# Graph layer with mean neighbour aggregation, ReLU, residual and layer normalisation

A Trainium2 kernel in raw Bass, and a series of changes to it. Each change is traced through the code, then its result is given.

After a prologue that splits the product of `x` and `B` into three bf16 parts in `x3_dram` and ranks the edges, a flag selects a fast or a general path. The fast path handles Q = 25 groups of up to 512 nodes in RUNS = 16 runs each: PE gathers rows from `xwin` into `slot` by one-hot matmuls, ACT copies them to `xg`, and PE adds them into the accumulators by a second one-hot matmul. Pool fetches the remaining rows by indirect DMA, and DVE builds the one-hot operands. For each finished group DVE takes sums and counts, applies the layer and normalises into `O`, with ACT supplying the square root, while SP loads `brow`, `x4` and `base4` and stores `O`. Two-deep buffers are indexed by `q % 2`, and explicit semaphores such as `aggregated`, `xg_ready`, `normed` and `stored` order the engines.

## The inputs

The reference program's inputs, by name, type and shape:

~~~text
x: float32 [12500, 128]
src: int32 [200000]
dst: int32 [200000]
L0_gnn_W_lin: float32 [128, 128]
L0_gnn_b_lin: float32 [128]
L0_gnn_W_msg: float32 [128, 128]
L0_gnn_b_msg: float32 [128]
L0_gnn_W_upd: float32 [256, 128]
L0_gnn_b_upd: float32 [128]
~~~

## The kernel

This version passes the check below. Parts that the changes do not touch are left out, as marked.

~~~python
from contextlib import ExitStack
import math
import numpy as np
import concourse.bass as bass
from concourse import mybir
P = 128
def gnn_program(nc, x, src, dst, w_lin, b_lin, w_msg, b_msg, w_upd, b_upd, out):
    f32, f16, bf16 = mybir.dt.float32, mybir.dt.float16, mybir.dt.bfloat16
    i32, u32 = mybir.dt.int32, mybir.dt.uint32
    ALU, ACT, AX = mybir.AluOpType, mybir.ActivationFunctionType, mybir.AxisListType
    N, F = x.shape
    E = src.shape[0]
    C, EC, EP, T = 80, 2500, 125, 20
    assert C * EC == E and EP * T == EC
    U = C // 2
    TP = T // 2
    CS = 20
    NS = C // CS
    ENDS = [10, 20, 30, 37, 40]
    NSL = len(ENDS)
    SLABS = [(2 * a, 2 * b) for a, b in zip([0] + ENDS, ENDS)]
    assert ENDS[-1] == U and all(b - a <= CS for a, b in SLABS)
    H = 100
    Q = H // 4
    SL = 32
    LEV, RAR = 3, 3
    NSP, DEEP = LEV + RAR, 8 - LEV
    ROTS, STEP = 32, 5
    EPS = 1e-5
    F3 = 3 * F
    FG = F3 + 2
    CP = 64
    CD = C - CP
    RUNS = CP // 4
    def n_win(c):
        return math.ceil((4.356 * c + 5.35) / SL) if c < CP else 12
    RUN_WIN = [n_win(4 * g + 3) for g in range(RUNS)]
    NK = max(RUN_WIN)
    WIN_AT = [sum(RUN_WIN[:g]) for g in range(RUNS + 1)]
    NWIN = WIN_AT[RUNS]
    FIRST_RUN = [min(g for g in range(RUNS) if RUN_WIN[g] > k) for k in range(NK)]
    HOT_AT = [sum(RUNS - f for f in FIRST_RUN[:k]) for k in range(NK)]
    assert RUN_WIN == sorted(RUN_WIN) and all(n_win(4 * g) > 0 for g in range(RUNS))
    def hot_at(g, k):
        return HOT_AT[k] + g - FIRST_RUN[k]
    LISTS = [4 if b > CP else 3 for _, b in SLABS]
    DMA_SLAB = LISTS.index(4)
    LISTS_TO = [sum(LISTS[:k]) for k in range(NSL + 1)]
    NROWS = sum(a < CP for a, _ in SLABS)
    XB, XJ = 25, 4
    XR = N - (XB - 1) * P * XJ
    XRP = XR // XJ
    assert XRP * XJ == XR and 0 < XRP <= P
    PAD = 3 * P
    x3_dram = nc.dram_tensor("x3", [N + PAD, F3], bf16, kind="Internal").ap()
    base_dram = nc.dram_tensor("base", [N, F], f32, kind="Internal").ap()
    rows_dram = nc.dram_tensor("rows", [H, 4, RUNS, SL], f16, kind="Internal").ap()
    FA = F + 4
    NA = Q * 4 * P
    f_acc = nc.dram_tensor("f_acc", [NA, FA], f32, kind="Internal").ap()
    ctx = ExitStack()
    with ctx:
        def sb(name, shape, dt):
            return ctx.enter_context(nc.sbuf_tensor(name, shape, dt))
        def ps(name, shape, dt=f32):
            return ctx.enter_context(nc.psum_tensor(name, shape, dt))
        def sem(name):
            return ctx.enter_context(nc.semaphore(name))
        WIN_BYTES = NWIN * F3 * 2
        AREA_BYTES = 117248 + 2048
        big = sb("big", [P, (WIN_BYTES + AREA_BYTES) // 4], f32)
        def shaped(flat, text, /, **sizes):
            return flat.rearrange(text, **sizes)
        def size(dt):
            return 2 if dt in (f16, bf16) else 4
        class Area:
            def __init__(self, at, end):
                self.at, self.end = at, end
            def take(self, n, dt):
                bytes_ = (n * size(dt) + 31) // 32 * 32
                a = big[:, self.at // 4:(self.at + bytes_) // 4]
                self.at += bytes_
                assert self.at <= self.end, (self.at, self.end)
                return (a if dt == f32 else a.bitcast(dt))[:, 0:n]
# ... lines 85 to 103 left out
        OH = [shaped(one_a.take(2 * T * H, f16), "p (a h j) -> p a h j", h=H, j=2) for _ in range(4)]
        OHSV = [shaped(one_a.take(2 * T * 2 * SL, f16), "p (a v n j) -> p a v n j", v=2, n=SL, j=2) for _ in range(2)]
        one_b = one_a
        Qf = one_b.take(2 * T * H, f16)
        OHS = shaped(one_b.take(2 * T * SL, f16), "p (a n j) -> p a n j", n=SL, j=2)
# ... lines 109 to 125 left out
        NB, NW_, NL, NX, ND = 2, 2, 4, 4, CD // 2
        NLD = 4
        W = [shaped(two.take(NWIN * P, bf16), "p (w n) -> p w n", n=P) for _ in range(NW_)]
        brow = [shaped(two.take(RUNS * P, f16), "p (h g n) -> p g h n", h=4, n=SL) for _ in range(NB)]
        L = [shaped(two.take(8 * P, bf16), "p (b a n j) -> p b a n j", b=2, a=2, j=2) for _ in range(NL)]
# ... lines 131 to 138 left out
        S = shaped(two.take(4 * F, f32), "p (h f) -> p h f", h=4)
        x4 = [shaped(two.take(4 * F, f32), "p (h f) -> p h f", h=4) for _ in range(2)]
        base4 = [shaped(two.take(4 * F, f32), "p (h f) -> p h f", h=4) for _ in range(2)]
        Y = shaped(two.take(4 * F, f32), "p (h f) -> p h f", h=4)
        O = [shaped(two.take(4 * F, f32), "p (h f) -> p h f", h=4) for _ in range(2)]
# ... lines 144 to 182 left out
        AB = sb("AB", [P, 4, F], f32)
# ... lines 184 to 198 left out
        acc = [accs[:, h, :] for h in range(4)]
        slot = [ps(f"slot{i}", [P, 2, 512]) for i in range(2)]
        NH = 5
        Q_ps = [acc[2 + b][0:EP, 0:T * NH * 2] for b in range(2)]
        R_ps = [acc[b][0:EP, 0:2 * H] for b in range(2)]
        T_ps = [acc[2 + b][0:H, 0:4 * SL] for b in range(2)]
        names = ("dst_rows_loaded weights_loaded pads_stored tables_set consts_set iota_cast low_spread low_turned low_ready "
                 "flag_ready flag_summed flag_known rows_ready wT_made wT_taken w_made w_taken dve_made edges_ready "
                 "x_turned xT_taken base_made base_taken constant_added hi_cast r1_made mid_cast lo_made OH_ready R_made R_taken Q_made Q_added ranks_taken route_ready T_made T_taken decoded lo_ready lo_laid lo_taken dm_ready sv_made spills_ready "
                 "rows_stored wins_loaded numbers_ready rare_ready rare_loaded W_ready L_ready Ld_ready Lsp_ready xg_ready ones_set "
                 "half_added aggregated dma_added spilled counts_taken sums_taken counts_turned S_read S_turned var_ready std_ready normed "
                 "f_pads f_zeroed f_loaded f_gathered f_eq_ready f_made f_rows_ready f_added f_fin_loaded f_S_ready f_turned f_taken "
                 "f_h_made f_var_ready f_std_ready f_normed f_stored f_last_set f_going").split()
        s = {n: sem("s_" + n) for n in names}
        edges_loaded = [sem(f"s_edges_loaded{i}") for i in range(NS)]
        x_loaded = [sem(f"s_x_loaded{i}") for i in range(2)]
        base_stored = [sem(f"s_base_stored{i}") for i in range(2)]
        base4_loaded = [sem(f"s_base4_loaded{i}") for i in range(2)]
        x3_stored = [sem(f"s_x3_stored{i}") for i in range(2)]
        brow_loaded = [sem(f"s_brow_loaded{i}") for i in range(NB)]
        x4_loaded = [sem(f"s_x4_loaded{i}") for i in range(2)]
        pair_loaded = [sem(f"s_pair_loaded{i}") for i in range(ND)]
        spill_loaded = [sem(f"s_spill_loaded{v}") for v in range(LEV)]
        stored = [sem(f"s_stored{i}") for i in range(2)]
        gathered = [sem(f"s_gathered{lane}") for lane in range(4)]
        ORDER = [g for a in range(RUNS // 2) for g in (a + RUNS // 2, a)]
        LAYER, ROOT, NORM = 7, 11, 12
        def l_of(R, i):
            return L[R // 2 % NL][:, R % 2, i // 2, :, i % 2]
        FIRST_ADD = 3
        PAIR_RUNS, SPILL_RUNS = [4, 6, 8, 10, 11, 13, 15, 17], [5, 7, 9, 12, 14, 16]
        assert len(PAIR_RUNS) == ND and len(SPILL_RUNS) == NSP
        GATHERS = []
        for r in range(RUNS + 2):
            if r in SPILL_RUNS and SPILL_RUNS.index(r) < LEV:
                GATHERS.append(("spill", SPILL_RUNS.index(r)))
            if r in PAIR_RUNS:
                GATHERS += [("chunk", 2 * PAIR_RUNS.index(r)), ("chunk", 2 * PAIR_RUNS.index(r) + 1)]
        PAIR_NODES, WIN_FROM = [2, 5, 8, 11], 5
        RARE_AFTER = GATHERS.index(("chunk", 8))
        def by_quad(flat, k):
            n = SLABS[k][1] - SLABS[k][0]
            return flat[:, 0:Q * n].rearrange("p (q c) -> p q c", c=n)
        def lists_of(k):
            places = [by_quad(slot[z][:, j, :], k) for z, j in ((0, 0), (0, 1), (1, 0), (1, 1))]
            return places[0:2] + places[2:3] * (LISTS[k] - 3) + places[3:4]
        def xb_rows(b):
            return (P if b < XB - 1 else XRP)
        def two_chunks(a, u):
            return a[0:EP, 2 * u:2 * u + 2, :].rearrange("p c (a j) -> p (c a) j", j=2)
        def bc(a, n):
            return a.unsqueeze(2).to_broadcast([a.shape[0], a.shape[1], n])
        block = ctx.enter_context(nc.Block())
        @block.sync
        def _(sp):
# ... lines 254 to 262 left out
            def load_x(b):
                if b >= 2:
                    sp.wait_ge(s["x_turned"], b - 1)
                n = xb_rows(b)
                sp.dma_start(x_blk[b % 2][0:n, :], x[b * P * XJ:b * P * XJ + n * XJ, :]
                             .rearrange("(p j) f -> p (j f)", j=XJ)).then_inc(x_loaded[b % 2], 16)
            def store_x3(b):
                sp.wait_ge(s["lo_made"], b + 1)
                n = xb_rows(b)
                sp.dma_start(x3_dram[b * P * XJ:b * P * XJ + n * XJ, :].rearrange("(p j) f -> p j f", j=XJ),
                             x3_blk[b % 2][0:n, :, :]).then_inc(x3_stored[b % 2], 16)
            def store_base(b):
                sp.wait_ge(s["base_taken"], b + 1)
                n = xb_rows(b)
                sp.dma_start(base_dram[b * P * XJ:b * P * XJ + n * XJ, :].rearrange("(p j) f -> p (j f)", j=XJ),
                             base_blk[b % 2][0:n, :]).then_inc(base_stored[b % 2], 16)
# ... lines 279 to 292 left out
                sp.wait_ge(base_stored[k], 16 * ((XB + 1 - k) // 2))
            sp.wait_ge(s["edges_ready"], 2)
            def load_window(c):
                g, lane, n = c // 4, c % 4, n_win(c)
                low = sp.value_load(low_i[0:1, c:c + 1], min_val=0, max_val=N - 1)
                sp.dma_start(xwin[lane * SL:(lane + 1) * SL, WIN_AT[g]:WIN_AT[g] + n, :],
                             x3_dram[bass.ds(low, n * SL), :].rearrange("(k p) f -> p k f", p=SL)).then_inc(s["wins_loaded"], 16)
            for c in range(CP):
                load_window(c)
            def load_brow(q, lane):
                rows = rows_dram[q * 4:q * 4 + 4, lane, :, :].rearrange("h g n -> h (g n)").unsqueeze(0).to_broadcast([SL, 4, RUNS * SL])
                sp.dma_start(brow[q % NB][lane * SL:(lane + 1) * SL, :, :, :].rearrange("p g h n -> p h (g n)"), rows).then_inc(brow_loaded[q % NB], 16)
            sp.wait_ge(s["T_made"], U)
            sp.wait_ge(s["rows_stored"], 16 * NROWS)
            for lane in range(4):
                load_brow(0, lane)
            sp.wait_ge(s["flag_known"], 1)
            flag = sp.value_load(flag_i[0:1, 0:1], min_val=0, max_val=1)
            def fast():
                sp.wait_ge(s["lo_taken"], LISTS_TO[NSL])
                def halves(q, half, of):
                    if q < Q - 1:
                        at = (q * 4 + 2 * half) * P
                        return slice(0, P), slice(2 * half, 2 * half + 2), of[at:at + 2 * P, :].rearrange("(h p) f -> p h f", p=P)
                    n = (N - q * 4 * P) // P
                    at = (q * 4 + half * n) * P
                    end = at + n * P if half == 0 else N
                    if half == 0:
                        return slice(0, P), slice(0, n), of[at:end, :].rearrange("(h p) f -> p h f", p=P)
                    return slice(0, end - at), slice(n, n + 1), of[at:end, :].unsqueeze(1)
                def load_half(to, of, done, q, half):
                    if q >= 2:
                        sp.wait_ge(s["normed"], q - 1)
                    rows, hs, there = halves(q, half, of)
                    sp.dma_start(to[q % 2][rows, hs, :], there).then_inc(done[q % 2], 16)
                def store_half(q, half):
                    sp.wait_ge(s["normed"], q + 1)
                    rows, hs, there = halves(q, half, out)
                    sp.dma_start(there, O[q % 2][rows, hs, :]).then_inc(stored[q % 2], 16)
                def at_run(q, r):
                    sp.wait_ge(s["aggregated"], q * RUNS + r)
                sp.wait_ge(s["W_ready"], 1)
                load_brow(1, 0)
                load_brow(1, 1)
                at_run(0, 1)
                load_brow(1, 2)
                load_brow(1, 3)
                for q in range(Q):
                    for half, r in ((0, 2), (1, 3)):
                        at_run(q, r)
                        load_half(x4, x, x4_loaded, q, half)
                    for half, r in ((0, 5), (1, 6)):
                        at_run(q, r)
                        load_half(base4, base_dram, base4_loaded, q, half)
                    for lane in range(4):
                        if q + 2 < Q:
                            at_run(q, 8 + lane)
                            sp.wait_ge(s["W_ready"], q + 1)
                            load_brow(q + 2, lane)
                    for half, r in ((0, 13), (1, 15)):
                        if q > 0:
                            at_run(q, r)
                            store_half(q - 1, half)
                store_half(Q - 1, 0)
                store_half(Q - 1, 1)
                sp.wait_ge(stored[0], 32 * ((Q + 1) // 2))
                sp.wait_ge(stored[1], 32 * (Q // 2))
            def general():
                sp.wait_ge(s["f_pads"], 4)
                for k in range(NA // (10 * P)):
                    sp.dma_start(f_acc[k * 10 * P:(k + 1) * 10 * P, :].rearrange("(a p) f -> p a f", p=P),
                                 f_zero.unsqueeze(1).to_broadcast([P, 10, FA])).then_inc(s["f_zeroed"], 16)
                def load_tile(i, at, n):
                    sp.dma_start(f_srcc[0:n, :], src[bass.ds(at, n)].rearrange("(p a) -> p a", a=1)).then_inc(s["f_loaded"], 16)
                    sp.dma_start(f_dstc[0:n, :], dst[bass.ds(at, n)].rearrange("(p a) -> p a", a=1)).then_inc(s["f_loaded"], 16)
                    sp.dma_start(f_srcb[:, 0:n], src[bass.ds(at, n)].unsqueeze(0).to_broadcast([P, n])).then_inc(s["f_loaded"], 16)
                load_tile(0, 0, P)
                with sp.Fori(1, E // P) as i:
                    sp.wait_ge(s["f_added"], i * 16)
                    sp.sem_inc(s["f_going"], 1)
                    load_tile(i, i * P, P)
                sp.wait_ge(s["f_last_set"], 3)
                load_tile(E // P, E // P * P, E % P)
                sp.wait_ge(s["f_added"], 16 * (E // P + 1))
                def finish(n, rows):
                    sp.wait_ge(s["f_normed"], n + 1)
                    sp.sem_inc(s["f_going"], 1)
                    sp.dma_start(f_s[:, :], f_acc[bass.ds(n * P, P), :]).then_inc(s["f_fin_loaded"], 16)
                    sp.dma_start(f_x[0:rows, :], x[bass.ds(n * P, rows), :]).then_inc(s["f_fin_loaded"], 16)
                    sp.wait_ge(s["f_normed"], n + 2)
                    sp.sem_inc(s["f_going"], 1)
                    sp.dma_start(out[bass.ds(n * P, rows), :], f_o[0:rows, :]).then_inc(s["f_stored"], 16)
                    sp.wait_ge(s["f_stored"], n * 16 + 16)
                    sp.sem_inc(s["f_going"], 1)
                with sp.Fori(0, N // P) as n:
                    finish(n, P)
                finish(N // P, N % P)
# ... lines 390 to 394 left out
        def _(act):
# ... lines 396 to 408 left out
            def cast_mid(b):
                act.wait_ge(s["r1_made"], b + 1)
                n = xb_rows(b)
                act.activation(x3_blk[b % 2][0:n, :, F:2 * F], r1_blk[0:n, :].rearrange("p (j f) -> p j f", f=F),
                               ACT.Copy).then_inc(s["mid_cast"], 1)
            def take_R(u):
                act.wait_ge(s["R_made"], u + 1)
                if u >= 2:
                    act.wait_ge(s["Q_made"], u - 1)
                act.activation(R16[u % 2][0:EP, :, :, :].rearrange("p k h j -> p (k h) j"), bc(R_ps[u % 2], 2), ACT.Copy).then_inc(s["R_taken"], 1)
            def take_T(u):
# ... lines 420 to 423 left out
                at = 2 * u - SLABS[k][0]
                act.activation(T_sl[k % 2][0:H, at:at + 2, :, :].rearrange("p c v n -> p (c v n)"), T_ps[u % 2], ACT.Copy).then_inc(s["T_taken"], 1)
            def keep_slab(k):
                c0, c1 = SLABS[k]
                if c0 < CP:
                    act.wait_ge(s["dm_ready"], k + 1)
                    n = min(c1, CP) - c0
                    act.dma_start(rows_dram[:, :, c0 // 4:(c0 + n) // 4, :].rearrange("h i g n -> h i (g n)"),
                                  dm16[0:H, 0:n, :].rearrange("h (i g) n -> h i (g n)", i=4)).then_inc(s["rows_stored"], 16)
                if k > 0:
                    act.wait_ge(s["sv_made"], k)
                to = [by_quad(los_f, k), by_quad(dsp_f, k)] + [by_quad(dm_f, k)] * (LISTS[k] - 3) + [col_lo[:, :, c0:c1]]
                for n, of in enumerate(lists_of(k)):
                    act.wait_ge(s["lo_laid"], LISTS_TO[k] + n + 1)
                    if n == 2 and k > DMA_SLAB:
                        act.wait_ge(s["numbers_ready"], k - DMA_SLAB)
                    act.activation(to[n], of, ACT.Copy).then_inc(s["lo_taken"], 1)
            def take_xT(b):
                act.wait_ge(s["x_turned"], b + 1)
                if b > 0:
                    act.wait_ge(s["base_made"], b)
                act.activation(xT_blk, slot[0][:, 0, :], ACT.Copy).then_inc(s["xT_taken"], 1)
            def take_base(b):
                act.wait_ge(s["base_made"], b + 1)
                if b >= 2:
                    act.wait_ge(base_stored[b % 2], 16 * (b // 2))
                n = xb_rows(b)
                act.activation(base_blk[b % 2][0:n, :], slot[1][0:n, 0, :], ACT.Copy).then_inc(s["base_taken"], 1)
# ... lines 452 to 479 left out
            def fast():
                def take_rows(R, i):
                    act.wait_ge(gathered[i], R + 1)
                    if R >= NX and i == 0:
                        act.wait_ge(s["aggregated"], R - NX + 1)
                    act.activation(xg[R % NX][:, i, 0:F3], slot[i // 2][:, i % 2, 0:F3], ACT.Copy).then_inc(s["xg_ready"], 1)
                def take_root(q):
                    act.wait_ge(s["var_ready"], q + 1)
                    act.activation(std[:, :], mv[:, :, 1], ACT.Sqrt, bias=eps[:, :]).then_inc(s["std_ready"], 1)
                for q in range(Q + 1):
                    for r in range(RUNS):
                        if q < Q:
                            for i in range(4):
                                take_rows(q * RUNS + r, i)
                        if q > 0 and r == ROOT:
                            take_root(q - 1)
            def general():
                def finish(n):
                    act.wait_ge(s["f_var_ready"], n + 1)
                    act.activation(f_std, f_mv[:, 1:2], ACT.Sqrt, bias=eps[:, :]).then_inc(s["f_std_ready"], 1)
                with act.Fori(0, N // P + 1) as n:
                    finish(n)
# ... lines 502 to 506 left out
        def _(pool):
# ... lines 508 to 527 left out
            def fast():
                pool.wait_ge(s["T_made"], U)
                pool.wait_ge(s["rows_stored"], 16 * NROWS)
                pool.wait_ge(s["lo_taken"], LISTS_TO[NSL])
                pool.wait_ge(s["pads_stored"], 16)
                pool.wait_ge(s["numbers_ready"], NSL - DMA_SLAB)
                for k in range(2):
                    pool.wait_ge(x3_stored[k], 16 * ((XB + 1 - k) // 2))
                for k in range(NX):
                    pool.memset(xg[k][:, :, F3:FG], 1.0).then_inc(s["ones_set"], 1)
                pool.memset(xg_sp[:, :, F3:FG], 1.0).then_inc(s["ones_set"], 1)
                pool.memset(xg_r[:, :, F3:FG], 1.0).then_inc(s["ones_set"], 1)
                pool.memset(xg_d[:, :, F3:FG], 1.0).then_inc(s["ones_set"], 1)
                def load_chunk(q, c):
                    pool.indirect_dma_start(out=xg_d[:, c, 0:F3], out_offset=None, in_=x3_dram,
                                            in_offset=bass.IndirectOffsetOnAxis(ap=dst_at[:, q, c:c + 1], axis=0)).then_inc(pair_loaded[c // 2], 16)
                def load_spills(q, v):
                    pool.indirect_dma_start(out=xg_sp[:, v, 0:F3], out_offset=None, in_=x3_dram,
                                            in_offset=bass.IndirectOffsetOnAxis(ap=sp_i[:, q, v:v + 1], axis=0)).then_inc(spill_loaded[v], 16)
                for q in range(Q):
                    for i, (kind, n) in enumerate(GATHERS):
                        if q == 0 and i == RARE_AFTER:
                            pool.wait_ge(s["rare_ready"], 1)
                            for v in range(RAR):
                                pool.indirect_dma_start(out=xg_r[:, v, 0:F3], out_offset=None, in_=x3_dram,
                                                        in_offset=bass.IndirectOffsetOnAxis(ap=rare_i[:, v:v + 1], axis=0)).then_inc(s["rare_loaded"], 16)
                        if kind == "chunk":
                            if q > 0:
                                pool.wait_ge(s["dma_added"], (q - 1) * ND + n // 2 + 1)
                            load_chunk(q, n)
                        else:
                            if q > 0:
                                pool.wait_ge(s["spilled"], (q - 1) * NSP + n + 1)
                            load_spills(q, n)
            def general():
                pool.wait_ge(s["f_zeroed"], 16 * (NA // (10 * P)))
                def add_tile(i, parts):
                    pool.wait_ge(s["f_loaded"], i * 48 + 48)
                    pool.sem_inc(s["f_going"], 1)
                    pool.indirect_dma_start(out=f_g[:, 0:F], out_offset=None, in_=x,
                                            in_offset=bass.IndirectOffsetOnAxis(ap=f_dstc[:, 0:1], axis=0)).then_inc(s["f_gathered"], 16)
                    pool.wait_ge(s["f_rows_ready"], i + 1)
                    pool.sem_inc(s["f_going"], 1)
                    pool.indirect_dma_start(out=f_acc, out_offset=bass.IndirectOffsetOnAxis(ap=f_idx[:, 0:1], axis=0),
                                            in_=f_rows[:, :], in_offset=None, compute_op=ALU.add).then_inc(s["f_added"], 16)
                with pool.Fori(0, E // P + 1) as i:
                    add_tile(i, P)
# ... lines 575 to 579 left out
        def _(dve):
            made = [0]
            def mark(ins):
                made[0] += 1
                ins.then_inc(s["dve_made"], 1)
                return made[0]
            def after(n):
                dve.wait_ge(s["dve_made"], n)
# ... lines 588 to 622 left out
            nc.vector.tensor_copy(b_lin_w[:, :], b_lin_c[:, :].to_broadcast([P, P]))
            nc.vector.tensor_copy(b_msg_w[:, :], b_msg_c[:, :].to_broadcast([P, P])).then_inc(s["rows_ready"], 1)
            nc.vector.memset(flag4[:, 1:2], 0.0)
            def prepare(c0, c1):
                for k in range(c0 // CS, c1 // CS):
                    dve.wait_ge(edges_loaded[k], 32 if k < NS - 1 else 64)
                here, by_pair = slice(c0, c1), slice(c0 // 2, c1 // 2)
                sv_, dv_, low7 = src_i[0:EP, here, :], dst_i[0:EP, here, :], m7[0:EP, 0:c1 - c0, :]
                hi_, dup_ = hi[0:EP, here, :], dupc[0:EP, here, :]
                def node(v):
                    return nodes[0:EP, by_pair, v, :].rearrange("p u (c t) -> p u c t", c=2)
                def pairs(a):
                    return a.rearrange("p (u c) t -> p u c t", c=2)
# ... lines 636 to 653 left out
            def spread2(a, n):
                return a.unsqueeze(2).to_broadcast([a.shape[0], a.shape[1], n, 2])
            def tbl(a, pairs=T):
                return a.unsqueeze(1).to_broadcast([a.shape[0], pairs, a.shape[1], 2])
            def test_hi(u):
                if u >= 4:
                    dve.wait_ge(s["T_made"], u - 3)
                nc.vector.tensor_tensor(OH[u % 4][0:EP, :, :, :], spread2(two_chunks(hi, u), H), tbl(iota2h[0:EP, :, :]), ALU.is_equal).then_inc(s["OH_ready"], 1)
# ... lines 662 to 668 left out
            def split_2(b):
                dve.wait_ge(s["mid_cast"], b + 1)
                n = xb_rows(b)
                nc.vector.tensor_tensor(x3_blk[b % 2][0:n, :, 2 * F:F3], r1_blk[0:n, :].rearrange("p (j f) -> p j f", f=F), x3_blk[b % 2][0:n, :, F:2 * F], ALU.subtract).then_inc(s["lo_made"], 1)
# ... lines 673 to 688 left out
                def col(a):
                    return a[0:EP, :].rearrange("p (a j) -> p a j", j=2)
# ... lines 691 to 709 left out
            def decode(k):
                dve.wait_ge(s["T_taken"], ENDS[k])
                if k > 0:
                    dve.wait_ge(s["lo_taken"], LISTS_TO[k])
                    dve.wait_ge(s["rows_stored"], 16 * min(k, NROWS))
                n_c = SLABS[k][1] - SLABS[k][0]
                here = slice(0, n_c)
# ... lines 717 to 731 left out
            def spill_values(k):
# ... lines 733 to 741 left out
                if here.stop > CP:
# ... lines 743 to 746 left out
                    c0 = max(here.start, CP)
                    nc.vector.tensor_scalar(dst_at[:, :, c0 - CP:here.stop - CP], d_d[:, :, c0 - here.start:], 0.0, None, ALU.max).then_inc(s["numbers_ready"], 1)
            prepare(0, CS)
            test_hi(0)
# ... lines 751 to 801 left out
            def fast():
                dve.wait_ge(s["T_made"], U)
                dve.wait_ge(s["rows_stored"], 16 * NROWS)
                dve.wait_ge(s["lo_taken"], LISTS_TO[NSL])
                dve.wait_ge(s["numbers_ready"], NSL - DMA_SLAB)
                def hot_windows(q, k):
                    if k == 0:
                        dve.wait_ge(brow_loaded[q % NB], 64 * (q // NB + 1))
                        if q >= NW_:
                            for lane in range(4):
                                dve.wait_ge(gathered[lane], RUNS * (q - NW_ + 1))
                    f = FIRST_RUN[k]
                    ins = nc.vector.tensor_scalar(W[q % NW_][:, HOT_AT[k]:HOT_AT[k] + RUNS - f, :].rearrange("p g (h n) -> p g h n", n=SL),
                                                  brow[q % NB][:, f:RUNS, :, :], iota_k[:, k:k + 1], None, ALU.is_equal)
                    if k == NK - 1:
                        ins.then_inc(s["W_ready"], 1)
                def hot_nodes(P_):
                    q, a = P_ // (RUNS // 2), P_ % (RUNS // 2)
                    if P_ >= NL:
                        dve.wait_ge(s["aggregated"], 2 * (P_ - NL + 1))
                    for b in range(2):
                        g = ORDER[2 * a + b]
                        cols = col_lo[:, q, g * 4:g * 4 + 4].rearrange("p (a j) -> p a j", j=2)
                        ins = nc.vector.tensor_tensor(L[P_ % NL][:, b, :, :, :], spread2(cols, P), tbl(iota_lo[:, :, :], 2), ALU.is_equal)
                    ins.then_inc(s["L_ready"], 1)
                def hot_dma_nodes(q, e):
                    D_ = q * ND // 2 + e
                    if D_ >= NLD:
                        dve.wait_ge(s["dma_added"], 2 * (D_ - NLD + 1))
                    cols = col_lo[:, q, CP + e * 4:CP + e * 4 + 4].rearrange("p (a j) -> p a j", j=2)
                    nc.vector.tensor_tensor(L_d[D_ % NLD][:, :, :, :], spread2(cols, P), tbl(iota_lo[:, :, :], 2), ALU.is_equal).then_inc(s["Ld_ready"], 1)
                def hot_spills(q):
                    if q > 1:
                        dve.wait_ge(s["spilled"], (q - 1) * NSP)
                    cols = sp_lo[:, q, 0:NSP].rearrange("p (a j) -> p a j", j=2)
                    nc.vector.tensor_tensor(L_sp[q % 2], spread2(cols, P), tbl(iota_lo[:, :, :], NSP // 2), ALU.is_equal).then_inc(s["Lsp_ready"], 1)
                def take_sums(q, half):
                    if half == 0:
                        dve.wait_ge(s["half_added"], q + 1)
                    else:
                        dve.wait_ge(s["aggregated"], (q + 1) * RUNS)
                    if q > 0:
                        dve.wait_ge(s["S_read"], q)
                    hs = slice(2 * half, 2 * half + 2)
                    nc.vector.tensor_scalar(cnt[:, 0, hs], accs[:, hs, F3], 1.0, None, ALU.max).then_inc(s["counts_taken"], 1)
                    nc.vector.tensor_scalar(cnt[:, 2, hs], accs[:, hs, F3], 1.0, None, ALU.min)
                    nc.vector.tensor_reduce(S[:, hs, :], accs[:, hs, 0:F3].rearrange("p h (k f) -> p h f k", k=3), AX.X, ALU.add).then_inc(s["sums_taken"], 1)
                def turn_counts(q):
                    dve.wait_ge(s["counts_taken"], 2 * q + 2)
                    nc.vector.reciprocal(cnt[:, 1, :], cnt[:, 0, :]).then_inc(s["counts_turned"], 1)
                def add_constant(q):
                    dve.wait_ge(s["sums_taken"], 2 * q + 2)
                    dve.wait_ge(base4_loaded[q % 2], 32 * (q // 2 + 1))
                    k = mark(nc.vector.tensor_tensor(base4[q % 2], base4[q % 2], const_rep.unsqueeze(1).to_broadcast([P, 4, F]), ALU.add))
                    after(k)
                    for h in range(4):
                        ins = nc.vector.scalar_tensor_tensor(out=base4[q % 2][:, h, :], in0=bmsg_rep, scalar=cnt[:, 2, h:h + 1], in1=base4[q % 2][:, h, :],
                                                             op0=ALU.mult, op1=ALU.add)
                    ins.then_inc(s["constant_added"], 1)
                def layer(q):
                    if q > 0:
                        dve.wait_ge(s["normed"], q)
                    dve.wait_ge(s["constant_added"], q + 1)
                    dve.wait_ge(s["counts_turned"], q + 1)
                    dve.wait_ge(x4_loaded[q % 2], 32 * (q // 2 + 1))
                    for h in range(4):
                        ins = nc.vector.scalar_tensor_tensor(out=Y[:, h, :], in0=S[:, h, :], scalar=cnt[:, 1, h:h + 1], in1=base4[q % 2][:, h, :], op0=ALU.mult, op1=ALU.add)
                    ins.then_inc(s["S_read"], 1)
                    dve.wait_ge(s["S_read"], q + 1)
                    k = mark(nc.vector.scalar_tensor_tensor(out=Y, in0=Y, scalar=0.0, in1=x4[q % 2], op0=ALU.max, op1=ALU.add))
                    after(k)
                    for h in range(4):
                        k = mark(nc.vector.bn_stats(stats[:, h, :], Y[:, h, :]))
                    after(k)
                    for h in range(4):
                        ins = nc.vector.bn_aggr(mv[:, h, :], stats[:, h, :])
                    ins.then_inc(s["var_ready"], 1)
                def norm(q):
                    dve.wait_ge(s["std_ready"], q + 1)
                    k = mark(nc.vector.reciprocal(rstd[:, :], std[:, :]))
                    after(k)
                    k = mark(nc.vector.scalar_tensor_tensor(out=shift[:, :], in0=mv[:, :, 0], scalar=-1.0, in1=rstd[:, :], op0=ALU.mult, op1=ALU.mult))
                    if q >= 2:
                        dve.wait_ge(stored[q % 2], 32 * (q // 2))
                    after(k)
                    for h in range(4):
                        ins = nc.vector.tensor_scalar(O[q % 2][:, h, :], Y[:, h, :], rstd[:, h:h + 1], shift[:, h:h + 1], ALU.mult, ALU.add)
                    ins.then_inc(s["normed"], 1)
                def place_rare():
                    of = rare_of.rearrange("p r (q l) -> p r q l", l=DEEP)
                    k = mark(nc.vector.tensor_tensor(is_rare, deep_at[:, :].unsqueeze(1).to_broadcast([P, RAR, Q * DEEP]), bc(rare[:, 0:RAR], Q * DEEP), ALU.is_equal))
                    after(k)
                    test = is_rare.rearrange("p r (q l) -> p r q l", l=DEEP)
                    k = mark(nc.vector.tensor_tensor(of, test, sp_i[:, :, LEV:8].unsqueeze(1).to_broadcast([P, RAR, Q, DEEP]), ALU.mult))
                    after(k)
                    k = mark(nc.vector.tensor_reduce(rare_f, rare_of, AX.X, ALU.add))
                    after(k)
                    nc.vector.tensor_copy(rare_i, rare_f).then_inc(s["rare_ready"], 1)
                    k = mark(nc.vector.tensor_tensor(of, test, sp_lo[:, :, LEV:8].unsqueeze(1).to_broadcast([P, RAR, Q, DEEP]), ALU.mult))
                    after(k)
# ... lines 902 to 910 left out
                for q in range(Q + 1):
                    for r in range(RUNS):
                        P_ = q * (RUNS // 2) + r // 2 + 2
# ... lines 914 to 931 left out
            def general():
                made[0] = before_branch
                dve.wait_ge(brow_loaded[0], 64)
                dve.wait_ge(s["T_made"], U)
                dve.wait_ge(s["rows_stored"], 16 * NROWS)
                dve.wait_ge(s["numbers_ready"], NSL - DMA_SLAB)
                dve.wait_ge(s["lo_taken"], LISTS_TO[NSL])
                nc.vector.memset(f_zero, 0.0).then_inc(s["f_pads"], 1)
# ... lines 940 to 945 left out
                def tile(i):
# ... lines 947 to 955 left out
                    dve.wait_ge(s["dve_made"], i * 4 + (made[0] + 3))
                    nc.vector.scalar_tensor_tensor(out=f_dup, in0=f_dup, scalar=1.0, in1=trash[:, :], op0=ALU.min, op1=ALU.mult).then_inc(s["dve_made"], 1)
                    dve.wait_ge(s["dve_made"], i * 4 + (made[0] + 4))
                    nc.vector.tensor_tensor(f_idx, f_dup, f_srccf, ALU.max)
# ... lines 960 to 971 left out
                    def link(ins, k):
                        ins.then_inc(s["dve_made"], 1)
                        dve.wait_ge(s["dve_made"], n * 6 + (made[0] + k))
# ... lines 975 to 998 left out
        def _(pe):
# ... lines 1000 to 1043 left out
            def lay_slab(k):
                pe.wait_ge(s["decoded"], k + 1)
                pe.wait_ge(s["xT_taken"], min(ENDS[k] + 3, XB))
                for n in ("base_taken", "hi_cast", "r1_made"):
                    pe.wait_ge(s[n], min(ENDS[k] + 2, XB))
                if k > 0:
                    pe.wait_ge(s["lo_taken"], LISTS_TO[k])
# ... lines 1051 to 1102 left out
            def fast():
                pe.wait_ge(s["T_taken"], U)
                pe.wait_ge(s["wins_loaded"], 16 * CP)
                pe.wait_ge(s["ones_set"], NX + 3)
                NR = Q * RUNS
                APART, TAKEN, FREED = 2.4, 5.1, 14.0
                ended, filled = {}, {}
                never = float("inf")
                def gather_step(R, lane, k):
                    q, g = R // RUNS, ORDER[R % RUNS]
                    c = 4 * g + lane
                    if k == 0 and R % RUNS == 0 and lane == 0:
                        pe.wait_ge(s["W_ready"], q + 1)
                    if k == 0 and R > 0:
                        pe.wait_ge(s["xg_ready"], 4 * (R - 1) + lane + 1)
                    rows, last = slice(lane * SL, (lane + 1) * SL), k == n_win(c) - 1
                    ins = nc.tensor.matmul(slot[lane // 2][:, lane % 2, 0:F3], W[q % NW_][rows, hot_at(g, k), :], xwin[rows, WIN_AT[g] + k, :],
                                           start=k == 0, stop=last)
                    if last:
                        ins.then_inc(gathered[lane], 1)
                def add_step(R, lane, i):
                    q, r = divmod(R, RUNS)
                    if i == 0:
                        pe.wait_ge(s["xg_ready"], 4 * R + 4)
                        pe.wait_ge(s["L_ready"], R // 2 + 1)
                        if r == 0 and q > 0:
                            pe.wait_ge(s["sums_taken"], 2 * (q - 1) + lane // 2 + 1)
# ... lines 1130 to 1132 left out
                    if last and lane == 3:
                        ins.then_inc(s["aggregated"], 1)
                    elif last and lane == 1 and r == RUNS - 1:
                        ins.then_inc(s["half_added"], 1)
                def add_dma_step(q, lane, d, j):
                    D_ = q * ND // 2 + d // 2
                    if j == 0:
                        pe.wait_ge(pair_loaded[d], 32 * (q + 1))
                        pe.wait_ge(s["Ld_ready"], D_ + 1)
                    rows = slice(lane * SL, (lane + 1) * SL)
                    ins = nc.tensor.matmul(acc[lane][:, 0:F3 + 1], L_d[D_ % NLD][rows, d % 2, :, j], xg_d[rows, 2 * d + j, 0:F3 + 1], start=False, stop=False)
                    if j == 1 and lane == 3:
                        ins.then_inc(s["dma_added"], 1)
                def add_spill_step(q, lane, v):
                    if v < LEV:
                        pe.wait_ge(spill_loaded[v], 16 * (q + 1))
                    else:
                        pe.wait_ge(s["rare_loaded"], 16 * RAR)
                    pe.wait_ge(s["Lsp_ready"], q + 1)
                    rows_of = xg_sp[:, v, :] if v < LEV else xg_r[:, v - LEV, :]
                    rows = slice(lane * SL, (lane + 1) * SL)
                    ins = nc.tensor.matmul(acc[lane][:, 0:F3 + 1], L_sp[q % 2][rows, v // 2, :, v % 2], rows_of[rows, 0:F3 + 1], start=False, stop=False)
                    if lane == 3:
                        ins.then_inc(s["spilled"], 1)
                evicted = {}
                def taken(R, lane):
                    if (R, lane) not in evicted:
                        free = ended.get((("add", R - NX), 3), never) if R >= NX else 0.0
                        before = (taken(R, lane - 1) if lane > 0 else taken(R - 1, 3)) if R + lane > 0 else 0.0
                        at = max(filled.get((R, lane), never) + TAKEN, free + TAKEN, before + APART)
                        if at == never:
                            return never
                        evicted[R, lane] = at
                    return evicted[R, lane]
                def lane_of(lane):
                    def after_lane_before(key, at=0.0):
                        return lambda: max(at, ended.get((key, lane - 1), never) if lane > 0 else 0.0)
                    for R in range(NR + 2):
                        if R < NR:
# ... lines 1172 to 1218 left out
            def general():
                nc.tensor.transpose(slot[0][:, 1, 0:P], tri_f[:, :], ident[:, :]).then_inc(s["S_turned"], 1)
                with pe.Fori(0, E // P + 1) as i:
                    pe.wait_ge(s["f_eq_ready"], i + 1)
                    pe.wait_ge(s["f_gathered"], i * 16 + 16)
                    nc.tensor.matmul(acc[0][:, 0:FA], f_eq, f_g, start=True, stop=True).then_inc(s["f_made"], 1)
                with pe.Fori(0, N // P + 1) as n:
                    pe.wait_ge(s["f_S_ready"], n + 1)
                    nc.tensor.transpose(acc[1][:, 0:P], f_S, ident[:, :])
                    nc.tensor.transpose(acc[1][:, P:2 * P], f_x, ident[:, :]).then_inc(s["f_turned"], 1)
                    pe.wait_ge(s["f_taken"], n + 1)
                    nc.tensor.matmul(acc[1][:, 2 * P:3 * P], f_ST, B, start=True, stop=False)
                    nc.tensor.matmul(acc[1][:, 2 * P:3 * P], f_xT, A, start=False, stop=False)
                    nc.tensor.matmul(acc[1][:, 2 * P:3 * P], ones[:, :], const_pad[:, :], start=False, stop=True).then_inc(s["f_h_made"], 1)
# ... lines 1233 to 1236 left out
_INS = ["x", "src", "dst", "L0_gnn_W_lin", "L0_gnn_b_lin", "L0_gnn_W_msg", "L0_gnn_b_msg", "L0_gnn_W_upd", "L0_gnn_b_upd"]
def kernel(**inputs):
# ... lines 1239 to 1242 left out
    for name in _INS:
        a = np.ascontiguousarray(inputs[name])
        arrays[f"in_{name}"] = a
        args.append(nc.dram_tensor(f"in_{name}", a.shape, mybir.dt.from_np(a.dtype), kind="ExternalInput").ap())
    shape = arrays["in_x"].shape
    out = nc.dram_tensor("out_0", shape, mybir.dt.float32, kind="ExternalOutput").ap()
# ... lines 1249 to 1252 left out
~~~

## The check

Each version is built for the chip and then run in the instruction-level simulator with its race detector on. The run must end, and the outputs must be finite and agree with the reference within bounds. A version can fail by a data race (a PSUM bank conflict among them), a semaphore race, a deadlock, NaN or inf, wrong values, a read of memory that it has not written, or a refusal by the build. The simulator fills memory that was never written with NaN and refuses most reads of bytes that still belong to an earlier tile.

## Change 1, to the kernel above

~~~diff
--- before.py
+++ after.py
@@ -882,7 +882,7 @@
                     after(k)
                     k = mark(nc.vector.scalar_tensor_tensor(out=shift[:, :], in0=mv[:, :, 0], scalar=-1.0, in1=rstd[:, :], op0=ALU.mult, op1=ALU.mult))
                     if q >= 2:
-                        dve.wait_ge(stored[q % 2], 32 * (q // 2))
+                        dve.wait_ge(stored[q % 2], 16 * (q // 2))
                     after(k)
                     for h in range(4):
                         ins = nc.vector.tensor_scalar(O[q % 2][:, h, :], Y[:, h, :], rstd[:, h:h + 1], shift[:, h:h + 1], ALU.mult, ALU.add)
~~~

The change lowers the count of `stored[q % 2]` that `norm(q)` awaits before writing `O[q % 2]`, from 32 to 16 per earlier group of that parity. Two things are to be checked: whether both `store_half` reads of `O[q % 2]` for group q - 2 are ordered before `norm(q)` overwrites it, and whether SP's closing waits on `stored` still cover every store to `out`.

`store_half` adds 16 to `stored[q % 2]` per half, so the q // 2 earlier groups of a parity add 32 * (q // 2). SP issues both stores of group q - 2 at runs 13 and 15 of iteration q - 1, ahead of `load_half(x4, x, x4_loaded, q, half)` in iteration q. Those stores and half 0 of that load span 128 partitions. By the Trainium skill, page "DMA: Bandwidth & Descriptors", each then uses all 16 DMA engines, and an engine's semaphore increment lands only after every earlier write of that engine.

`layer(q)` awaits `x4_loaded[q % 2]` at 32 * (q // 2 + 1), which includes all 16 increments of half 0. `norm(q)` follows `layer(q)` through `var_ready` and `std_ready`. Both stores have therefore finished, and `stored[q % 2]` already stands at 32 * (q // 2), when the lowered wait is reached.

At the end SP awaits 32 * 13 = 416 and 32 * 12 = 384. Thirteen even and twelve odd groups with two halves of 16 give exactly these totals, so every store is covered.

Verdict: it passes the check.

Result: the version passed the check.

## Change 2, on top of change 1

~~~diff
--- before.py
+++ after.py
@@ -222,7 +222,7 @@
         stored = [sem(f"s_stored{i}") for i in range(2)]
         gathered = [sem(f"s_gathered{lane}") for lane in range(4)]
         ORDER = [g for a in range(RUNS // 2) for g in (a + RUNS // 2, a)]
-        LAYER, ROOT, NORM = 7, 11, 12
+        LAYER, ROOT, NORM = 7, 8, 9
         def l_of(R, i):
             return L[R // 2 % NL][:, R % 2, i // 2, :, i % 2]
         FIRST_ADD = 3
@@ -851,7 +851,7 @@
                     nc.vector.reciprocal(cnt[:, 1, :], cnt[:, 0, :]).then_inc(s["counts_turned"], 1)
                 def add_constant(q):
                     dve.wait_ge(s["sums_taken"], 2 * q + 2)
-                    dve.wait_ge(base4_loaded[q % 2], 32 * (q // 2 + 1))
+                    dve.wait_ge(base4_loaded[q % 2], 16 * (q // 2 + (2 if q == Q - 1 else 1)))
                     k = mark(nc.vector.tensor_tensor(base4[q % 2], base4[q % 2], const_rep.unsqueeze(1).to_broadcast([P, 4, F]), ALU.add))
                     after(k)
                     for h in range(4):
@@ -863,7 +863,7 @@
                         dve.wait_ge(s["normed"], q)
                     dve.wait_ge(s["constant_added"], q + 1)
                     dve.wait_ge(s["counts_turned"], q + 1)
-                    dve.wait_ge(x4_loaded[q % 2], 32 * (q // 2 + 1))
+                    dve.wait_ge(x4_loaded[q % 2], 16 * (q // 2 + (2 if q == Q - 1 else 1)))
                     for h in range(4):
                         ins = nc.vector.scalar_tensor_tensor(out=Y[:, h, :], in0=S[:, h, :], scalar=cnt[:, 1, h:h + 1], in1=base4[q % 2][:, h, :], op0=ALU.mult, op1=ALU.add)
                     ins.then_inc(s["S_read"], 1)
~~~

The change moves `ROOT` and `NORM` to runs 8 and 9 and lowers the `base4_loaded` and `x4_loaded` thresholds in `add_constant` and `layer`. Two things are to be checked: whether those thresholds imply that both `load_half` transfers of group q have landed before `base4` and `x4` are read, and whether the waits on `var_ready` and `std_ready` at the new runs close no cycle.

`load_half` moves half a group and adds 16 to `done[q % 2]`. For group 0 SP calls it on `base4` at runs 5 and 6, so two transfers take `base4_loaded[0]` to 16 and then to 32. `add_constant(0)` now awaits 16 * (0 // 2 + 1) = 16, and its other wait, on `sums_taken`, counts DVE's own work. The next line reads and rewrites all four blocks of `base4[0]`, while the second transfer writes blocks `2:4`.

A wait for 16 can be met after either increment, so it does not show that the second half has landed: a semaphore race. At group 2 the threshold is 32, which group 0 alone reaches. `layer` has its threshold on `x4_loaded` lowered in the same way, but it awaits `constant_added`, so `add_constant(0)` comes first.

At the second place, for q < Q - 1, ACT reaches `take_root(q)` after `take_rows` of run 8 of group q + 1, which awaited `aggregated` at 16 * (q + 1) + 5. Group q is then fully accumulated and `layer(q)` needs no later copy by ACT, so that move closes no cycle.

Verdict: it fails with a semaphore race.

Result: the version failed with a semaphore race.

~~~text
SemaphoreRace: DVE (I-9510) waits for semaphore $194 s_base4_loaded0 >= 16, which can be met by SP (I-1144) (incremented it to 16) and also by SP (I-1146) (incremented it to 32): on hardware the wait may pass after either.
~~~

## Change 3, on top of change 1

~~~diff
--- before.py
+++ after.py
@@ -299,64 +299,47 @@
                              x3_dram[bass.ds(low, n * SL), :].rearrange("(k p) f -> p k f", p=SL)).then_inc(s["wins_loaded"], 16)
             for c in range(CP):
                 load_window(c)
-            def load_brow(q, lane):
-                rows = rows_dram[q * 4:q * 4 + 4, lane, :, :].rearrange("h g n -> h (g n)").unsqueeze(0).to_broadcast([SL, 4, RUNS * SL])
-                sp.dma_start(brow[q % NB][lane * SL:(lane + 1) * SL, :, :, :].rearrange("p g h n -> p h (g n)"), rows).then_inc(brow_loaded[q % NB], 16)
+            def load_brow(q):
+                if q >= NB:
+                    sp.wait_ge(s["W_ready"], q - NB + 1)
+                for lane in range(4):
+                    rows = rows_dram[q * 4:q * 4 + 4, lane, :, :].rearrange("h g n -> h (g n)").unsqueeze(0).to_broadcast([SL, 4, RUNS * SL])
+                    sp.dma_start(brow[q % NB][lane * SL:(lane + 1) * SL, :, :, :].rearrange("p g h n -> p h (g n)"), rows).then_inc(brow_loaded[q % NB], 16)
             sp.wait_ge(s["T_made"], U)
             sp.wait_ge(s["rows_stored"], 16 * NROWS)
-            for lane in range(4):
-                load_brow(0, lane)
+            load_brow(0)
             sp.wait_ge(s["flag_known"], 1)
             flag = sp.value_load(flag_i[0:1, 0:1], min_val=0, max_val=1)
             def fast():
                 sp.wait_ge(s["lo_taken"], LISTS_TO[NSL])
-                def halves(q, half, of):
-                    if q < Q - 1:
-                        at = (q * 4 + 2 * half) * P
-                        return slice(0, P), slice(2 * half, 2 * half + 2), of[at:at + 2 * P, :].rearrange("(h p) f -> p h f", p=P)
-                    n = (N - q * 4 * P) // P
-                    at = (q * 4 + half * n) * P
-                    end = at + n * P if half == 0 else N
-                    if half == 0:
-                        return slice(0, P), slice(0, n), of[at:end, :].rearrange("(h p) f -> p h f", p=P)
-                    return slice(0, end - at), slice(n, n + 1), of[at:end, :].unsqueeze(1)
-                def load_half(to, of, done, q, half):
+                def load_x4(q):
                     if q >= 2:
                         sp.wait_ge(s["normed"], q - 1)
-                    rows, hs, there = halves(q, half, of)
-                    sp.dma_start(to[q % 2][rows, hs, :], there).then_inc(done[q % 2], 16)
-                def store_half(q, half):
+                    n = min(N - q * 4 * P, 4 * P) // P
+                    for to, of, done in ((x4, x, x4_loaded), (base4, base_dram, base4_loaded)):
+                        sp.dma_start(to[q % 2][:, 0:n, :], of[q * 4 * P:(q * 4 + n) * P, :].rearrange("(h p) f -> p h f", p=P)).then_inc(done[q % 2], 16)
+                        if q == Q - 1:
+                            rest = N - (q * 4 + n) * P
+                            sp.dma_start(to[q % 2][0:rest, n, :], of[(q * 4 + n) * P:N, :]).then_inc(done[q % 2], 16)
+                def store(q):
                     sp.wait_ge(s["normed"], q + 1)
-                    rows, hs, there = halves(q, half, out)
-                    sp.dma_start(there, O[q % 2][rows, hs, :]).then_inc(stored[q % 2], 16)
-                def at_run(q, r):
-                    sp.wait_ge(s["aggregated"], q * RUNS + r)
+                    n = min(N - q * 4 * P, 4 * P) // P
+                    sp.dma_start(out[q * 4 * P:(q * 4 + n) * P, :].rearrange("(h p) f -> p h f", p=P), O[q % 2][:, 0:n, :]).then_inc(stored[q % 2], 16)
+                    if q == Q - 1:
+                        rest = N - (q * 4 + n) * P
+                        sp.dma_start(out[(q * 4 + n) * P:N, :], O[q % 2][0:rest, n, :]).then_inc(stored[q % 2], 16)
                 sp.wait_ge(s["W_ready"], 1)
-                load_brow(1, 0)
-                load_brow(1, 1)
-                at_run(0, 1)
-                load_brow(1, 2)
-                load_brow(1, 3)
+                load_brow(1)
+                load_x4(0)
+                load_x4(1)
                 for q in range(Q):
-                    for half, r in ((0, 2), (1, 3)):
-                        at_run(q, r)
-                        load_half(x4, x, x4_loaded, q, half)
-                    for half, r in ((0, 5), (1, 6)):
-                        at_run(q, r)
-                        load_half(base4, base_dram, base4_loaded, q, half)
-                    for lane in range(4):
-                        if q + 2 < Q:
-                            at_run(q, 8 + lane)
-                            sp.wait_ge(s["W_ready"], q + 1)
-                            load_brow(q + 2, lane)
-                    for half, r in ((0, 13), (1, 15)):
-                        if q > 0:
-                            at_run(q, r)
-                            store_half(q - 1, half)
-                store_half(Q - 1, 0)
-                store_half(Q - 1, 1)
-                sp.wait_ge(stored[0], 32 * ((Q + 1) // 2))
-                sp.wait_ge(stored[1], 32 * (Q // 2))
+                    if q + 2 < Q:
+                        load_brow(q + 2)
+                    store(q)
+                    if q + 2 < Q:
+                        load_x4(q + 2)
+                sp.wait_ge(stored[0], 16 * ((Q + 1) // 2 + 1))
+                sp.wait_ge(stored[1], 16 * (Q // 2))
             def general():
                 sp.wait_ge(s["f_pads"], 4)
                 for k in range(NA // (10 * P)):
@@ -851,7 +834,7 @@
                     nc.vector.reciprocal(cnt[:, 1, :], cnt[:, 0, :]).then_inc(s["counts_turned"], 1)
                 def add_constant(q):
                     dve.wait_ge(s["sums_taken"], 2 * q + 2)
-                    dve.wait_ge(base4_loaded[q % 2], 32 * (q // 2 + 1))
+                    dve.wait_ge(base4_loaded[q % 2], 16 * (q // 2 + (2 if q == Q - 1 else 1)))
                     k = mark(nc.vector.tensor_tensor(base4[q % 2], base4[q % 2], const_rep.unsqueeze(1).to_broadcast([P, 4, F]), ALU.add))
                     after(k)
                     for h in range(4):
@@ -863,7 +846,7 @@
                         dve.wait_ge(s["normed"], q)
                     dve.wait_ge(s["constant_added"], q + 1)
                     dve.wait_ge(s["counts_turned"], q + 1)
-                    dve.wait_ge(x4_loaded[q % 2], 32 * (q // 2 + 1))
+                    dve.wait_ge(x4_loaded[q % 2], 16 * (q // 2 + (2 if q == Q - 1 else 1)))
                     for h in range(4):
                         ins = nc.vector.scalar_tensor_tensor(out=Y[:, h, :], in0=S[:, h, :], scalar=cnt[:, 1, h:h + 1], in1=base4[q % 2][:, h, :], op0=ALU.mult, op1=ALU.add)
                     ins.then_inc(s["S_read"], 1)
~~~

The change rewrites SP's fast path to move whole groups through `load_brow`, `load_x4` and `store`, without the `aggregated` waits, and adjusts the load thresholds. Two things are to be checked: whether the thresholds on `x4_loaded`, `base4_loaded` and `stored` match the increments for every group, the last included, and whether SP's in-order waits on `W_ready` and `normed` can all be met while protecting the reused buffers.

`load_x4` and `store` add 16 per group and semaphore, and a second 16 when `q == Q - 1`. For group q the thresholds are 16 * (q // 2 + 1), and 16 * (12 + 2) = 224 for group 24; twelve even groups at 16 plus one at 32 make 224. `norm(q)` awaits 16 * (q // 2), one store for each earlier group of the parity. The closing waits are 224 and 192, the exact totals of `stored`.

`load_brow(q)` awaits `W_ready` at q - 1, raised by the last instruction of `hot_windows(q - 2)`, the reader of that `brow` slot. `load_x4(q + 2)` awaits `normed` at q + 1, and `norm(q)` follows `layer(q)`, the reader of `x4` and `base4`.

When SP waits for `normed` at q + 1, it has issued `brow` through group q + 2, `x4` and `base4` through q + 1 and stores through q - 1. ACT's `take_root(q)` falls in iteration q + 1, whose windows need `brow` of q + 1, and `norm(q)` needs the store of q - 2. Every input precedes the wait, so it is met. The `W_ready` wait of `load_brow(q + 2)` is for `hot_windows(q)`, whose own waits are for `brow` of q and the gathers of q - 2, both already past once `store(q - 1)` has seen `normed` at q.

Verdict: it passes the check.

Result: the version passed the check.

## Change 4, on top of change 3

~~~diff
--- before.py
+++ after.py
@@ -222,7 +222,7 @@
         stored = [sem(f"s_stored{i}") for i in range(2)]
         gathered = [sem(f"s_gathered{lane}") for lane in range(4)]
         ORDER = [g for a in range(RUNS // 2) for g in (a + RUNS // 2, a)]
-        LAYER, ROOT, NORM = 7, 11, 12
+        LAYER, ROOT, NORM = 7, 8, 9
         def l_of(R, i):
             return L[R // 2 % NL][:, R % 2, i // 2, :, i % 2]
         FIRST_ADD = 3
@@ -846,7 +846,7 @@
                         dve.wait_ge(s["normed"], q)
                     dve.wait_ge(s["constant_added"], q + 1)
                     dve.wait_ge(s["counts_turned"], q + 1)
-                    dve.wait_ge(x4_loaded[q % 2], 16 * (q // 2 + (2 if q == Q - 1 else 1)))
+                    dve.wait_ge(x4_loaded[q % 2], 32 * (q // 2 + 1))
                     for h in range(4):
                         ins = nc.vector.scalar_tensor_tensor(out=Y[:, h, :], in0=S[:, h, :], scalar=cnt[:, 1, h:h + 1], in1=base4[q % 2][:, h, :], op0=ALU.mult, op1=ALU.add)
                     ins.then_inc(s["S_read"], 1)
~~~

The change moves `ROOT` and `NORM` to runs 8 and 9 and sets the `x4_loaded` threshold in `layer` to 32 * (q // 2 + 1). Two things are to be checked: whether the transfers `load_x4` can issue before `layer(q)` completes raise `x4_loaded[q % 2]` to that threshold, and whether the waits on `var_ready` and `std_ready` at the new runs close no cycle.

`load_x4(q)` issues one transfer into `x4[q % 2]` per group, with a second only when `q == Q - 1`. Before its loop SP calls `load_x4(0)` and `load_x4(1)`, which raise `x4_loaded[0]` and `x4_loaded[1]` to 16 each. `layer(0)` now awaits `x4_loaded[0]` at 32 * (0 // 2 + 1) = 32, so 16 are missing.

The next transfer that counts on `x4_loaded[0]` is `load_x4(2)`. In SP's order it stands behind `store(0)`, which awaits `normed` at 1, and it awaits `normed` at 1 itself. Only `norm(0)` raises that count. `norm(0)` awaits `std_ready` at 1, `take_root(0)` awaits `var_ready` at 1, and `var_ready` is raised at the end of `layer(0)`, which is held on the missing 16. The circle is closed.

The second place only decides where ACT halts. With `ROOT` at 8 it stops in group 1 after `take_rows` of run 8, so `xg_ready` stays at 25 * 4 = 100 and PE soon has no further rows. The moved run adds no wait of its own; the threshold in `layer` holds every engine.

Verdict: it deadlocks.

Result: the version deadlocked.

~~~text
DeadlockException: Deadlock detected!
simulate(): machine quiescent with 28 timeline(s) still parked — deadlock:
  core 0 I-1148: parked on SemWait { wait: SyncWait { sync_type: semaphore, id: 166, ant_name: Some("s_normed"), wait_mode: sem_ge_imm, wait_value: Some(1), wait_reg: None }, receive_overhead_ns: 0 }
  core 0 I-17972: parked on DeviceAcquire { device: Engine { engine: PE, component: WAIT_STAGE }, role: OTHER, parts: DeviceParts { mask: 65535, mode: 0 } }
  core 0 I-17972: parked on SemWait { wait: SyncWait { sync_type: semaphore, id: 153, ant_name: Some("s_xg_ready"), wait_mode: sem_ge_imm, wait_value: Some(101), wait_reg: None }, receive_overhead_ns: 29 }
  core 0 I-17973: parked on DeviceAcquire { device: Engine { engine: PE, component: WAIT_STAGE }, role: OTHER, parts: DeviceParts { mask: 65535, mode: 0 } }
[cut]
~~~
